# A change to a kernel

A Trainium2 kernel in raw Bass. Each change is traced through the code before it is run; then its result is given, and at the end why.

## The inputs

From the reference program:

~~~python
kernel_name = 'mk_vit_tower_d1_tok_img768_r4_37714f'
~~~

The reference program's inputs, by name, type and shape:

~~~text
x: float32 [64, 3, 112, 112]
L0_tok_ln1_g: float32 [3840]
L0_tok_ln1_b: float32 [3840]
L0_tok_w1: float32 [3840, 192]
L0_tok_b1: float32 [192]
L0_tok_ln2_g: float32 [960]
L0_tok_ln2_b: float32 [960]
L0_tok_w2: float32 [960, 192]
L0_tok_b2: float32 [192]
L0_attn_ln_g: float32 [192]
L0_attn_ln_b: float32 [192]
L0_attn_qw: float32 [192, 192]
L0_attn_qb: float32 [192]
L0_attn_kw: float32 [192, 192]
L0_attn_kb: float32 [192]
L0_attn_vw: float32 [192, 192]
L0_attn_vb: float32 [192]
L0_attn_inw: float32 [576, 192]
L0_attn_inb: float32 [576]
L0_attn_mow: float32 [192, 192]
L0_attn_mob: float32 [192]
L0_attn_ow: float32 [192, 192]
L0_attn_ob: float32 [192]
L0_ffn_norm1_w: float32 [192]
L0_ffn_norm1_b: float32 [192]
L0_ffn_qkv_w: float32 [576, 192]
L0_ffn_qkv_b: float32 [576]
L0_ffn_proj_w: float32 [192, 192]
L0_ffn_proj_b: float32 [192]
L0_ffn_norm2_w: float32 [192]
L0_ffn_norm2_b: float32 [192]
L0_ffn_w_gate: float32 [192, 8]
L0_ffn_W1: float32 [8, 192, 768]
L0_ffn_b1: float32 [8, 768]
L0_ffn_W2: float32 [8, 768, 192]
L0_ffn_b2: float32 [8, 192]
~~~

## The kernel

This version passes the check below. Parts that the changes do not touch are left out, as marked.

~~~python
from contextlib import ExitStack
import concourse.bass as bass
from concourse import mybir
F32 = mybir.dt.float32
BF16 = mybir.dt.bfloat16
I32 = mybir.dt.int32
U32 = mybir.dt.uint32
ALU = mybir.AluOpType
ACT = mybir.ActivationFunctionType
X = mybir.AxisListType.X
P = 128
B = 64
G = 7
T = G * G
D = 192
H2 = D // 2
EPS = 1e-5
CELL = 16
NC = 8
CH = 3
KC = CELL * CELL * CH // P
PATCH = 5 * CELL * CELL * CH
WAVE = PATCH // 4
NA = 7 * B
NB = 6 * B
WH = 6
WHD = D // WH
NWT = 11
POS = 66
FRONT = 0
STAT = 34
AH = 12
AHD = D // AH
NP = B // 2
E = 8
HID = 768
HC = HID // P
LOW = D - P
W1C = HID + HID // 2
ROWS = 128
NT = (2 * B * T + E * (ROWS - 1)) // ROWS
R = B * T + ROWS
DX = D + 1
NROW = E * R + ROWS
FAR = 1 << 20
TT = (T + 1) // 2
PIECES = [(q, lo, hi) for lo, hi in ((0, T - 1), (T - 1, T)) for q in range(2)]
UNIT_AT = [(1, 2, 16), (2, 1, 16), (3, 0, 32)]
C_ID = 0
C_MK = C_ID + P
C_INV = C_MK + 10
C_SIX = C_INV + 4
C_KM = C_SIX + 2
C_NH = C_KM + 6
C_EPS = C_NH + 2
C_EI = C_EPS + 2
C_VAL = C_EI + E
C_ER = C_VAL + 2
C_J = C_ER + E
C_L8 = C_J + NT
C_TRI = C_L8 + E * E
C_ROW = C_TRI + P
C_SW = C_ROW + 2 * NP
C_SC = C_SW + 6 * STAT
NCONST = C_SC + 2
def run_slots(eng, n, depth, slot, unroll=2, start=0, stop=None):
    def at(t, k, u, full):
        def item(lag):
            if not full and not 0 <= t - lag < n:
                return None
            return (t - lag, (u - lag) % unroll, k + (u - lag) // unroll)
        return item
    first = -(-(depth - 1) // unroll)
    last = n // unroll
    for t in range(start, first * unroll if stop is None else stop):
        slot(at(t, t // unroll, t % unroll, False))
    if stop is not None:
        return
    with eng.Fori(first, last) as k:
        for u in range(unroll):
            slot(at(unroll * k + u, k, u, True))
    for t in range(last * unroll, n + depth - 1):
        slot(at(t, t // unroll, t % unroll, False))
class Windows:
    def __init__(self, nc, ctx, sb, sem, A, const, ones, xnT, wqkv, colg, mowT, owT, hall, base_d, h2_d, pe1, pt1, pp, s):
        self.A = A
        self.mowR = sb("mowR", [P, H2])
        self.nc, self.const, self.xnT, self.wqkv, self.colg, self.mowT, self.owT = nc, const, xnT, wqkv, colg, mowT, owT
        self.hall, self.base_d, self.h2_d, self.pe1, self.pt1, self.pp, self.s = hall, base_d, h2_d, pe1, pt1, pp, s
        own = ExitStack()
# ... lines 91 to 105 left out
        self.stg_set, self.stg_used, self.qkv_mm, self.qkv_out, self.qkv_free = sem("stg_set"), sem("stg_used"), sem("qkv_mm"), sem("qkv_out"), sem("qkv_free")
        self.w_sc, self.w_ex, self.w_pv, self.w_o, self.o_T, self.o_out = sem("w_sc"), sem("w_ex"), sem("w_pv"), sem("w_o"), sem("o_T"), sem("o_out")
        self.so_mm, self.so_out, self.pooled, self.gelu_set, self.acc_set = sem("so_mm"), sem("so_out"), sem("pooled"), sem("gelu_set"), sem("acc_set")
        self.st3_set, self.mix_mm, self.h2_set = [sem("st3_set0"), sem("st3_set1")], sem("mix_mm"), sem("h2_set")
    def gpsimd(self, pool):
        nc = self.nc
        def add_up(item):
            if not item(0):
                return
            i = item(0)[0]
            if not isinstance(i, int) or i < NWT - 1:
                pool.wait_ge(self.w_prod, i + 2)
            if not isinstance(i, int) or i > 0:
                pool.wait_ge(self.o_T, i)
            pool.wait_ge(self.w_pv, i + 1)
            nc.gpsimd.tensor_tensor(self.ob[:], self.pv[:, :, 0], self.pv[:, :, 1], ALU.add)
            pool.drain()
            nc.gpsimd.tensor_tensor(self.ob[:], self.ob[:], self.pv[:, :, 2], ALU.add).then_inc(self.w_o, 1)
        run_slots(pool, NWT, 3, add_up)
        def mix(item):
            i, u, _ = item(0)
            if u % 2 == 0:
                pool.wait_ge(self.mix_mm, i + 1)
                pool.wait_ge(self.acc_set, i + 1)
                nc.gpsimd.tensor_copy(self.st3[0:H2, u], self.accT[:, :, bass.ds(2 * i, 2), :].rearrange("p h t b -> p h (t b)")).then_inc(self.st3_set[0], 1)
        run_slots(pool, TT, 1, mix, 4)
    def tensor(self, pe, begin):
        nc, mm = self.nc, self.nc.tensor.matmul
        pe1, pt1, pp, stg = self.pe1, self.pt1, self.pp, self.stg
# ... lines 135 to 181 left out
        run_slots(pe, NWT, 4, slot, start=1)
        pe.wait_ge(self.so_out, NWT)
        def mix(item):
            i, u, h = item(0)
            pe.wait_ge(self.st3_set[u % 2], 2 * h + u // 2 + 1)
            pe.wait_ge(self.h2_set, i + 1)
            mm(pe1[:, u, 0:D], self.st3[0:H2, u, 0], self.owT[0:H2, 0], start=True, stop=False)
            mm(pe1[:, u, 0:D], self.st3[:, u, 1], self.owT[:, 1], start=False, stop=True).then_inc(self.mix_mm, 1)
        run_slots(pe, TT, 1, mix, 4)
    def stage(self, act, i, u):
        if isinstance(i, int) and i < 2:
            act.wait_ge(self.s["tok_mm"], 25)
        else:
            act.wait_ge(self.stg_used, i - 1)
        for h in range(2):
            src = self.xnT[:, h, bass.ds(FRONT + 6 * i, 6), :].rearrange("p (w s) b -> p s w b", s=3)
            last = self.nc.scalar.activation(self.stg[0:H2, u, h].rearrange("p s (w b) -> p s w b", w=2), src, ACT.Copy)
        last.then_inc(self.stg_set, 1)
    def scalar(self, act, begin):
        nc = self.nc
        pe1, pt1, pp, gall, colg = self.pe1, self.pt1, self.pp, self.gall, self.colg
        def gelus(parts):
            act.drain()
            for a, b in parts:
                part = gall[:, :, a:b].rearrange("p h t b -> p h (t b)")
                nc.scalar.activation(part, part, ACT.Gelu).then_inc(self.gelu_set, 1)
        def qkv(i, u, s):
            if s == 0 and not (isinstance(i, int) and i < 2):
                act.wait_ge(self.qkv_free, i - 1)
            act.wait_ge(self.qkv_mm, 3 * i + s + 1)
            b = 2 * ((u + s) % 2)
            y = pp if isinstance(i, int) and i == 0 and s == 1 else pe1[:, b:b + 2]
            nc.scalar.activation(self.qkv[:, u, s].rearrange("p (n f) -> p n f", n=2), y[:, :, 0:288], ACT.Copy).then_inc(self.qkv_out, 1)
        def slot(item):
            a, b, c = item(0), item(1), item(3)
# ... lines 217 to 229 left out
            if c:
                i, u, _ = c
                act.wait_ge(self.o_T, i + 1)
                nc.scalar.activation(self.oT[:], pt1[:, :, 0:3 * P], ACT.Copy).then_inc(self.o_out, 1)
                if isinstance(i, int) and i == NWT - 1:
                    gelus(((0, 16), (16, 32), (32, 48)))
# ... lines 236 to 247 left out
        run_slots(act, NWT, 4, slot, start=1)
        gelus(((48, 66),))
        def mix(item):
            i, u, _ = item(0)
            if u % 2 == 1:
                act.wait_ge(self.mix_mm, i + 1)
                act.wait_ge(self.acc_set, i + 1)
                nc.scalar.activation(self.st3[0:H2, u], self.accT[:, :, bass.ds(2 * i, 2), :].rearrange("p h t b -> p h (t b)"), ACT.Copy).then_inc(self.st3_set[1], 1)
        run_slots(act, TT, 1, mix, 4)
    def set_ones_row(self, dve):
        self.nc.vector.memset(self.stg[H2:H2 + 1, :, 1].rearrange("p u s n -> p u (s n)"), 1.0).then_inc(self.ones_row, 1)
    def pool_tokens(self, dve, src, dst, n):
        v, xnT = self.nc.vector, self.xnT
        out = xnT[:, :, dst:dst + n, :]
        x = [xnT[:, :, src + q:src + q + 3 * n - 2:3, :] for q in range(3)]
        v.tensor_tensor(out, x[0], x[1], ALU.add)
        dve.drain()
        v.tensor_tensor(out, out, x[2], ALU.add)
        dve.drain()
        v.tensor_scalar(out, out, 1 / 3, None, ALU.mult)
    def vector(self, dve, begin):
# ... lines 269 to 273 left out
        def slot(item):
# ... lines 275 to 286 left out
            dve.drain()
            v.tensor_tensor(sc[:], sc[:], mx[:].unsqueeze(2).to_broadcast([P, 3, 3, WH]), ALU.subtract).then_inc(self.w_sc, 1)
            dve.wait_ge(self.w_ex, i + 1)
            v.tensor_reduce(mx[:], ex[:].rearrange("p a b h -> p a h b"), X, ALU.add)
# ... lines 291 to 300 left out
            last.then_inc(self.w_pv, 1)
            dve.drain().then_inc(self.qkv_free, 1)
        if begin:
            return run_slots(dve, NWT, 3, slot, stop=2)
        run_slots(dve, NWT, 3, slot, start=2)
# ... lines 306 to 321 left out
        def mix(item):
            i, u, _ = item(0)
            dve.wait_ge(self.mix_mm, i + 5)
            row = self.hall[:, bass.ds(i, 1), :].rearrange("p o d -> p (o d)")
            v.tensor_tensor(row, row, self.pe1[:, u, 0:D], ALU.add).then_inc(self.h2_set, 1)
        run_slots(dve, TT, 1, mix, 4)
    def sync(self, sp, bs_st, heads):
        for n in range(4):
            sp.wait_ge(bs_st[n], 112)
        for dst, src in ((self.mowT[:], self.A["mowT"]), (self.mowR[:], self.A["mowR"]), (self.owT[0:H2], self.A["owT"]), (self.owT[H2:H2 + 1, 1, :], self.A["ob"])):
            sp.dma_start(dst, src).then_inc(self.s["ow_ld"], 16)
        sp.dma_start(self.hall[:, 0:TT], self.base_d.rearrange("(i t) b d -> (t b) i d", t=2)).then_inc(self.s["base_ld"], 16)
        if heads:
            sp.wait_ge(self.qkv_free, NWT)
            heads.load_weights(sp)
        for g in range(5):
            sp.wait_ge(self.h2_set, 5 * g + 9)
            for q in range(2):
                dst = self.h2_d.rearrange("b (i t) d -> t b i d", t=2)[q, :, 5 * g:5 * g + 5, :]
                sp.dma_start(dst, self.hall[q * B:(q + 1) * B, 5 * g:5 * g + 5]).then_inc(self.s["h2_st"], 16)
        if not heads:
            sp.wait_ge(self.s["h2_st"], 160)
class Heads:
    def __init__(self, nc, ctx, sb, sem, A, const, ones, colg, x2, kbd, hall, h2_d, xs_d, yy_d, out, pe1, pt1, pp, s):
        self.nc, self.A, self.const, self.ones, self.colg, self.x2, self.kbd, self.hall = nc, A, const, ones, colg, x2, kbd, hall
        self.h2_d, self.xs_d, self.yy_d, self.out = h2_d, xs_d, yy_d, out
        self.pe1, self.pt1, self.pp, self.s = pe1, pt1, pp, s
        self.wqk = sb("wqk", [H2 + 1, 2, 3 * D])
        self.wproj = sb("wproj", [H2 + 1, 2, D])
        self.wgate = sb("wgate", [H2, 2, E])
        self.n2 = sb("n2", [P, 2, D])
        self.gates = sb("gates", [P, NP, 2])
        self.egs = sb("egs", [P, NP])
        self.meta = sb("meta", [1, 3, NT], I32)
        self.w1s = sb("w1s", [P, E, W1C])
        self.w2s = sb("w2s", [P, E, HC * D])
        self.b1s = sb("b1s", [P, E, HC])
        self.b2s = sb("b2s", [P, E, D])
        own = ExitStack()
        self.st = sb("st", [P, 32], to=own)
        self.bn = sb("bn", [P, 2, 6], to=own)
        self.xh2 = sb("xh2", [P, D], to=own)
        self.xT2 = sb("xT2", [H2 + 1, 2, P], to=own)
        self.qT = sb("qT", [H2, 2, P], to=own)
        self.vbd = sb("vbd", [P, 2, 6, 2 * (AHD + 1)], to=own)
        self.pm = sb("pm", [P, AH, B], to=own)
        self.mx2 = sb("mx2", [P, AH], to=own)
        self.pT = sb("pT", [P, 6, P], to=own)
        self.on = sb("on", [P, D], to=own)
        self.onT = sb("onT", [H2 + 1, 2, P], to=own)
        self.xn = sb("xn", [P, 2, D], to=own)
        self.xsrc = sb("xsrc", [P, 2, 2, DX], to=own)
        self.xnT2 = sb("xnT2", [H2, 2, P], to=own)
        self.lg = sb("lg", [P, E], to=own)
        self.m8 = sb("m8", [P, E], to=own)
        self.i8 = sb("i8", [P, E], U32, to=own)
        self.idx = sb("idx", [P, 2], to=own)
        self.oh = sb("oh", [P, 2, E], to=own)
        self.ohs = sb("ohs", [P, E], to=own)
# ... lines 381 to 384 left out
        self.zero = sb("zero", [P, DX], to=own)
# ... lines 386 to 398 left out
        self.a_var, self.a_r, self.a_x, self.a_xh, self.a_T, self.a_xT = sem("a_var"), sem("a_r"), sem("a_x"), sem("a_xh"), sem("a_T"), sem("a_xT")
        self.a_qkv, self.a_q, self.a_v, self.a_k, self.b_s, self.b_sub = sem("a_qkv"), sem("a_q"), sem("a_v"), sem("a_k"), sem("b_s"), sem("b_sub")
        self.b_ex, self.b_pT, self.b_pTo, self.b_pv, self.b_on = sem("b_ex"), sem("b_pT"), sem("b_pTo"), sem("b_pv"), sem("b_on")
        self.c_T, self.c_out, self.c_proj, self.c_var, self.c_r = sem("c_T"), sem("c_out"), sem("c_proj"), sem("c_var"), sem("c_r")
        self.c_x, self.c_xn, self.c_nT, self.d_out, self.d_lg, self.d_oh = sem("c_x"), sem("c_xn"), sem("c_nT"), sem("d_out"), sem("d_lg"), sem("d_oh")
        self.d_rank, self.d_eg, self.d_dst, self.d_src = sem("d_rank"), sem("d_eg"), sem("d_dst"), sem("d_src")
        self.h_in, self.hw_ld, self.init, self.tot, self.meta_set = sem("h_in"), sem("hw_ld"), sem("init"), sem("tot"), sem("meta_set")
        self.zero_st, self.e_T, self.e_xT, self.e_h, self.e_g = sem("zero_st"), sem("e_T"), sem("e_xT"), sem("e_h"), sem("e_g")
        self.e_y, self.e_out, self.y_free, self.dum_set = sem("e_y"), sem("e_out"), sem("y_free"), sem("dum_set")
        self.o_st, self.res_set, self.d_lgo, self.xs_used, self.o_set = sem("o_st"), sem("res_set"), sem("d_lgo"), sem("xs_used"), sem("o_set")
        self.h_ld = [sem(f"h_ld{n}") for n in range(4)]
        self.scat = [sem("scat0"), sem("scat1")]
        self.e_w = [sem("e_w0"), sem("e_w1")]
# ... lines 412 to 414 left out
    def store(self, eng, n, q):
        eng.wait_ge(self.o_set, n + 1)
        for half, lo, hi in PIECES:
            if half == q:
                dst = self.out.rearrange("(i q) t d -> q t i d", q=2)[q, lo:hi, 4 * n:4 * n + 4]
                eng.dma_start(dst, self.hall[q * B + lo:q * B + hi, 4 * n:4 * n + 4]).then_inc(self.o_st, 16)
    def zero_tails(self, eng, experts):
        for e in experts:
            at = eng.value_load(self.meta[0:1, 2, e:e + 1], min_val=0, max_val=E * R - ROWS)
            eng.dma_start(self.xs_d[bass.ds(at, ROWS)], self.zero[:]).then_inc(self.zero_st, 16)
    def gpsimd(self, pool):
        nc, st, g = self.nc, self.st, self.nc.gpsimd
        pool.wait_ge(self.init, 2)
        eps, mhalf = self.const[:, C_EPS:C_EPS + 1], self.const[:, C_NH:C_NH + 1]
        def slot(item):
            a, b, c, d = item(0), item(4), item(3), item(7)
            if a:
# ... lines 432 to 454 left out
            if d:
                for k in range(2):
                    g.indirect_dma_start(self.xs_d[:, :], bass.IndirectOffsetOnAxis(ap=self.dst[:, u, k:k + 1], axis=0),
                                         self.xsrc[:, u, k], None, bounds_check=E * R - 1, oob_is_err=False).then_inc(self.scat[u], 16)
            if b:
                g.tensor_tensor(self.xn[:, b[1]], self.xn[:, b[1]], self.n2[:, 1], ALU.add).then_inc(self.c_xn, 1)
            if c:
# ... lines 462 to 466 left out
                rows = [t[:, bass.ds(i, 1), :].rearrange("p o d -> p (o d)") for t in (self.hall, self.x2)]
                g.tensor_tensor(rows[0], rows[0], rows[1], ALU.add).then_inc(self.res_set, 1)
        run_slots(pool, NP, 8, slot)
        held = self.xdum[:, 0:1], self.xdum[:, 1:2]
        def expert(item):
            if (a := item(4)):
# ... lines 473 to 479 left out
                g.indirect_dma_start(self.yy_d[:, :], bass.IndirectOffsetOnAxis(ap=self.yix[:, u:u + 1], axis=0),
                                     self.ys[:, u], None, bounds_check=2 * NP * P - 1, oob_is_err=False).then_inc(self.e_st[u], 16)
            if (b := item(1)):
                i, u, h = b
# ... lines 484 to 489 left out
    def vector(self, dve):
        nc, v, st, const, hall, x2 = self.nc, self.nc.vector, self.st, self.const, self.hall, self.x2
        pe1, pp = self.pe1, self.pp
        dve.drain()
        v.memset(self.pm[:], 0.0)
        v.memset(self.vbd[:], 0.0)
        dve.drain()
        v.memset(self.vbd[0:T, :, :, AHD:AHD + 1], 1.0)
        v.memset(self.vbd[B:B + T, :, :, 2 * AHD + 1:2 * AHD + 2], 1.0)
        v.memset(self.acc[:], 0.0)
        v.memset(self.xT2[H2:H2 + 1, 1], 1.0)
        v.memset(self.onT[H2:H2 + 1, 1], 1.0)
        v.memset(self.zero[:], 0.0)
        dve.drain()
        v.memset(self.zero[:, D:DX], float(FAR))
        dve.drain().then_inc(self.init, 2)
        dve.drain().then_inc(self.e_T, 2)
        dve.drain().then_inc(self.y_free, 2)
        dve.drain().then_inc(self.e_g, 4)
        dve.drain().then_inc(self.xs_used, 2)
        dve.drain().then_inc(self.d_src, 1)
        dve.wait_ge(self.hw_ld, 16 * 7)
        def row(t, i):
            return t[:, bass.ds(i, 1), :].rearrange("p o d -> p (o d)")
        def slot(item):
# ... lines 515 to 525 left out
            if n0 is not None:
                dve.wait_ge(self.h_in, n0 + 1)
                v.bn_stats(self.bn[:, 0], row(hall, n0))
            if n2 is not None:
# ... lines 530 to 549 left out
                v.tensor_copy(self.idx[:], self.i8[:, 0:2])
            if n1 is not None:
                dve.wait_ge(self.a_qkv, n1 + 1)
                for m in range(2):
                    for h in range(2):
                        k = pp[0:H2, 1, h * P + m * B:h * P + m * B + T].unsqueeze(1).to_broadcast([H2, 6, T])
                        last = v.tensor_tensor(self.kbd[:, m, h], k, const[0:H2, C_KM:C_KM + 6].unsqueeze(2).to_broadcast([H2, 6, T]), ALU.mult)
                last.then_inc(self.a_k, 1)
            dve.drain()
            if n6 is not None:
                for k in range(2):
                    v.tensor_scalar(self.oh[:, k], const[:, C_EI:C_EI + E], self.idx[:, k:k + 1], const[:, C_VAL:C_VAL + 1],
                                    ALU.is_equal, ALU.mult)
# ... lines 563 to 577 left out
            if n2 is not None:
                v.tensor_tensor(self.on[:].rearrange("p (h d) -> p h d", h=AH), o[:, :, 0:AHD],
                                self.mx2[:].unsqueeze(2).to_broadcast([P, AH, AHD]), ALU.mult).then_inc(self.b_on, 1)
            if n3 is not None:
                v.bn_aggr(st[:, 6:8], self.bn[:, 1]).then_inc(self.c_var, 1)
# ... lines 583 to 594 left out
        run_slots(dve, NP, 8, slot)
        dve.drain().then_inc(self.tot, 1)
        dve.wait_ge(self.tot, 2)
        nf, mf = self.nf, self.mf
        cnt, cnt256, nt, cum = (nf[:, n] for n in range(4))
# ... lines 600 to 632 left out
        v.tensor_tensor(self.meta[:, 2, 0:E], cnt[0:1], ers[0:1], ALU.add)
        dve.drain().then_inc(self.meta_set, 1)
        dve.wait_ge(self.d_eg, NP)
        g1, g2 = self.gates[:, :, 0], self.gates[:, :, 1]
# ... lines 637 to 670 left out
    def scalar(self, act):
        nc, f, pe1, pt1, pp, colg = self.nc, self.nc.scalar.activation, self.pe1, self.pt1, self.pp, self.colg
        act.wait_ge(self.init, 2)
        def slot(item):
            n0, n1, n2, n5, n6 = (item(lag) and item(lag)[0] for lag in (0, 1, 2, 5, 6))
            if n2 is not None:
                act.wait_ge(self.b_sub, n2 + 1)
                f(self.pm[:, :, 0:T], self.pm[:, :, 0:T], ACT.Exp, scale=AHD ** -0.5).then_inc(self.b_ex, 1)
            if n1 is not None:
                act.wait_ge(self.a_qkv, n1 + 1)
                f(self.qT[:], pp[0:H2, 0, 0:2 * P].rearrange("p (h n) -> p h n", h=2), ACT.Copy).then_inc(self.a_q, 1)
            if n5 is not None:
                act.wait_ge(self.c_nT, n5 + 1)
                f(self.xnT2[:], pe1[0:H2, 3, 0:2 * P].rearrange("p (h n) -> p h n", h=2), ACT.Copy).then_inc(self.d_out, 1)
            if n2 is not None:
                act.wait_ge(self.b_pT, n2 + 1)
                f(self.pT[:, 0:4].rearrange("p h n -> p (h n)"), pe1[:, 0], ACT.Copy)
                f(self.pT[:, 4:6].rearrange("p h n -> p (h n)"), pe1[:, 1, 0:2 * P], ACT.Copy).then_inc(self.b_pTo, 1)
            if n6 is not None:
                act.wait_ge(self.d_oh, n6 + 1)
                f(self.egs[:, bass.ds(n6, 1)], self.st[:, 12:13], ACT.Exp).then_inc(self.d_eg, 1)
            if n0 is not None:
                act.wait_ge(self.a_x, n0 + 1)
                f(self.xh2[:], self.x2[:, bass.ds(n0, 1), :].rearrange("p o d -> p (o d)"), ACT.Copy, scale=self.st[:, 3:4]).then_inc(self.a_xh, 1)
                act.wait_ge(self.a_T, n0 + 1)
                for h in range(2):
# ... lines 697 to 705 left out
            if n2 is not None:
                act.wait_ge(self.c_T, n2 + 1)
                f(self.onT[0:H2], pe1[0:H2, 2, 0:2 * P].rearrange("p (h n) -> p h n", h=2), ACT.Copy).then_inc(self.c_out, 1)
            if n5 is not None:
                u = item(5)[1]
                act.wait_ge(self.c_xn, n5 + 1)
                act.wait_ge(self.scat[u], 32 * item(5)[2])
                f(self.xsrc[:, u, :, 0:D], self.xn[:, u:u + 1].to_broadcast([P, 2, D]), ACT.Copy).then_inc(self.d_src, 1)
        run_slots(act, NP, 8, slot)
        act.wait_ge(self.meta_set, 1)
        self.zero_tails(act, range(1, E, 2))
        def expert(item):
            if not (b := item(1)):
                return
            i, u, h = b
            act.wait_ge(self.e_T, i + 3)
            f(self.xsT[:], pt1[:, u, 0:2 * ROWS].rearrange("p (h n) -> p h n", h=2), ACT.Copy).then_inc(self.e_xT, 1)
        def hidden(item):
            if not (b := item(2)):
                return
            i, u, h = b
            act.wait_ge(self.e_wc, i + 1)
            act.wait_ge(self.y_free, i + 1)
            act.wait_ge(self.e_h, i + 1)
            for c in range(HC):
                last = f(self.hT[:, u, c], pe1[:, 2 * u + c % 2, (c // 2) * ROWS:(c // 2 + 1) * ROWS], ACT.Gelu, bias=self.b1[:, u, c:c + 1])
                if c % 3 == 2:
                    last.then_inc(self.e_g, 1)
        def both(item):
            hidden(item)
            expert(item)
# ... lines 737 to 746 left out
    def tensor(self, pe):
        nc, mm, T_, pe1, pt1, pp = self.nc, self.nc.tensor.matmul, self.nc.tensor.transpose, self.pe1, self.pt1, self.pp
        ident, const = self.const[:, C_ID:C_ID + P], self.const
        pe.wait_ge(self.init, 2)
        pe.wait_ge(self.hw_ld, 16 * 7)
        def slot(item):
            n0, n1, n2, n3, n5, n6 = (item(lag) and item(lag)[0] for lag in (0, 1, 2, 3, 5, 6))
            if n2 is not None:
                pe.wait_ge(self.a_q, n2 + 1)
                pe.wait_ge(self.a_k, n2 + 1)
                pe.wait_ge(self.b_on, n2)
# ... lines 758 to 762 left out
            if n1 is not None:
                pe.wait_ge(self.a_xT, n1 + 1)
                pe.wait_ge(self.a_v, n1)
                pe.wait_ge(self.a_k, n1)
                for g in range(2):
                    for m in range(2):
                        for h in range(2):
                            rows = H2 + h
                            mm(pp[0:H2, g, m * P:(m + 1) * P], self.wqk[0:rows, h, g * D + m * H2:g * D + (m + 1) * H2],
                               self.xT2[0:rows, h], start=(h == 0), stop=(h == 1))
                for h in range(2):
                    last = mm(pp[:, 0, 256:256 + D], self.xT2[0:H2 + h, h], self.wqk[0:H2 + h, h, 2 * D:3 * D], start=(h == 0), stop=(h == 1))
                last.then_inc(self.a_qkv, 1)
            if n5 is not None:
                pe.wait_ge(self.c_xn, n5 + 1)
                pe.wait_ge(self.d_lgo, n5)
                for h in range(2):
                    last = T_(pe1[0:H2, 3, h * P:(h + 1) * P], self.xn[:, item(5)[1], h * H2:(h + 1) * H2], ident)
                last.then_inc(self.c_nT, 1)
            if n2 is not None:
                pe.wait_ge(self.b_ex, n2 + 1)
                for n in range(6):
                    last = T_(pe1[:, n // 4, (n % 4) * P:(n % 4 + 1) * P], self.pm[:, 2 * n:2 * n + 2].rearrange("p h k -> p (h k)"), ident)
                last.then_inc(self.b_pT, 1)
            if n3 is not None:
                pe.wait_ge(self.c_out, n3 + 1)
                mm(pe1[:, 2, 256:256 + D], self.onT[0:H2, 0], self.wproj[0:H2, 0], start=True, stop=False)
                mm(pe1[:, 2, 256:256 + D], self.onT[:, 1], self.wproj[:, 1], start=False, stop=True).then_inc(self.c_proj, 1)
            if n5 is not None:
                pe.wait_ge(self.d_out, n5 + 1)
                for h in range(2):
                    last = mm(pe1[:, 3, 256:256 + E], self.xnT2[:, h], self.wgate[:, h], start=(h == 0), stop=(h == 1))
                last.then_inc(self.d_lg, 1)
# ... lines 796 to 809 left out
            if n6 is not None:
                pe.wait_ge(self.d_oh, n6 + 1)
                pe.wait_ge(self.d_dst, n6)
                mm(pt1[:, 1, 0:E], self.ones[:], self.acc[:], start=True, stop=False)
                mm(pt1[:, 1, 0:E], const[:, C_TRI:C_TRI + P], self.ohs[:], start=False, stop=True).then_inc(self.d_rank, 1)
            if n2 is not None:
                pe.wait_ge(self.b_on, n2 + 1)
# ... lines 817 to 820 left out
        run_slots(pe, NP, 8, slot)
        pe.wait_ge(self.tot, 1)
        mm(pe1[:, 3, 0:E], self.ones[:], self.acc[:], start=True, stop=True).then_inc(self.tot, 1)
        pe.wait_ge(self.meta_set, 1)
        def expert(item):
            if (b := item(2)):
# ... lines 827 to 829 left out
                def chunk(n):
                    return pe1[:, 2 * u + n % 2, (n // 2) * ROWS:(n // 2 + 1) * ROWS]
# ... lines 832 to 849 left out
                last.then_inc(self.e_y, 1)
        pe.wait_ge(self.ew_ld, 16 * 4)
        run_slots(pe, NT, 5, expert)
    def load_weights(self, sp):
        A = self.A
        for dst, src in ((self.wqk[0:H2], A["qkvT"]), (self.wqk[H2:H2 + 1, 1], A["qkvb"]), (self.wproj[0:H2], A["projT"]),
                         (self.wproj[H2:H2 + 1, 1], A["projb"]), (self.wgate[:], A["wgate"]), (self.n2[:, 0], A["n2"][0:1].to_broadcast([P, D])),
                         (self.n2[:, 1], A["n2"][1:2].to_broadcast([P, D]))):
            sp.dma_start(dst, src).then_inc(self.hw_ld, 16)
    def sync(self, sp):
        A, hall = self.A, self.hall
        sp.wait_ge(self.s["h2_st"], 160)
        starts = (0, NP // 16, NP // 4, NP // 2, NP)
        for g in range(4):
            for q in range(2):
                src = self.h2_d.rearrange("(i q) t d -> q t i d", q=2)[q, 0:T]
                sp.dma_start(hall[q * B:q * B + T, starts[g]:starts[g + 1]], src[:, starts[g]:starts[g + 1]]).then_inc(self.h_ld[g], 16)
        for g in range(4):
            sp.wait_ge(self.h_ld[g], 32)
            sp.drain().then_inc(self.h_in, starts[g + 1] - starts[g])
        sp.wait_ge(self.init, 2)
        sp.dma_start(self.xs_d[E * R:E * R + ROWS], self.zero[:]).then_inc(self.zero_st, 16)
        pad = self.yy_d.rearrange("(p i k) d -> p (i k) d", i=NP, k=2)[T:B]
        sp.dma_start(pad, self.zero[0:B - T, 0:D].unsqueeze(1).to_broadcast([B - T, 2 * NP, D])).then_inc(self.zero_st, 16)
        for dst, src in ((self.w1s[:], A["W1"].rearrange("e p f -> p e f")), (self.w2s[:], A["W2"].rearrange("e p c d -> p e (c d)")),
                         (self.b1s[:], A["b1"].rearrange("e p c -> p e c")),
                         (self.b2s[:].rearrange("p e d -> p (e d)"), A["b2"].rearrange("e d -> (e d)").unsqueeze(0).to_broadcast([P, E * D]))):
            sp.dma_start(dst, src).then_inc(self.ew_ld, 16)
        sp.wait_ge(self.meta_set, 1)
        self.zero_tails(sp, range(0, E, 2))
        for n in range(2):
            sp.wait_ge(self.scat[n], 16 * NP)
        sp.wait_ge(self.zero_st, 16 * (E + 2))
        sp.wait_ge(self.d_eg, NP)
        def slot(item):
            i, u, h = item(0)
            at = sp.value_load(self.meta[0:1, 1, bass.ds(i, 1)], min_val=0, max_val=E * R)
            sp.wait_ge(self.e_T, i + 1)
            sp.wait_ge(self.xs_used, i + 1)
            sp.dma_start(self.xs[:, u], self.xs_d[bass.ds(at, ROWS)]).then_inc(self.e_w[u], 16)
        run_slots(sp, NT, 1, slot)
        sp.wait_ge(self.dum_set, 1)
        for n in range(2):
            sp.wait_ge(self.e_st[n], (NT + 1 - n) // 2 * 16)
        def load(n):
            for lo, hi in ((0, B + T - 1), (B + T - 1, B + T)):
                src = self.yy_d.rearrange("(p i k) d -> p i k d", i=NP, k=2)[lo:hi, 4 * n:4 * n + 4]
                sp.dma_start(self.yl[lo:hi, n % 4], src).then_inc(self.y_ld[n % 4], 16)
        for n in range(4):
            load(n)
        for n in range(NP // 4):
            self.store(sp, n, 0)
            if n + 4 < NP // 4:
                load(n + 4)
        sp.wait_ge(self.o_st, 512)
def build(nc, A, out, stop=99):
    ctx = ExitStack()
    with ctx:
        def sem(name):
            return ctx.enter_context(nc.semaphore(name))
        def ps(name, shape):
            return ctx.enter_context(nc.psum_tensor(name, shape, F32))
        def sb(name, shape, dt=F32, to=None):
            return (to or ctx).enter_context(nc.sbuf_tensor(name, shape, dt))
        def dram(name, shape, dt=F32):
            return nc.dram_tensor(name, shape, dt, kind="Internal").ap()
# ... lines 916 to 919 left out
        const = sb("const", [P, NCONST])
        ones = sb("ones", [P, P])
        ident = const[:, C_ID:C_ID + P]
        wqkv = sb("wqkv", [H2 + 1, 2, 3 * D])
        colg = sb("colg", [H2, 2, 5])
        e2 = ExitStack()
        x2 = sb("x2", [P, NP, D], to=e2)
        kbd = sb("kbd", [H2, 2, 2, 6, T], to=e2)
        e2.close()
        xnT = sb("xnT", [H2, 2, FRONT + POS, B])
        e1 = ExitStack()
        wm = sb("wm", [P, 4, KC, D + 1], to=e1)
        ww = sb("ww", [P, 6, D + 1], to=e1)
        s1b = sb("s1b", [P, D], to=e1)
# ... lines 934 to 963 left out
        pe1 = ps("pe1", [P, 4, 512])
        pt1 = ps("pt1", [P, 2, 512])
        pp = ps("pp", [P, 2, 512])
# ... lines 967 to 981 left out
        NTOK = 25
        s = {"xh_out": xh_out, "tok_mm": tok_mm, "fold_out": fold_out, "tok_free": tok_free, "ow_ld": sem("ow_ld"), "base_ld": sem("base_ld"), "h2_st": sem("h2_st")}
        hall = sb("hall", [P, NP, D])
        mowT = sb("mowT", [P, D])
        owT = sb("owT", [H2 + 1, 2, D])
        wins = Windows(nc, ctx, sb, sem, A, const, ones, xnT, wqkv, colg, mowT, owT, hall, base_d, h2_d, pe1, pt1, pp, s) if stop >= 2 else None
        heads = Heads(nc, ctx, sb, sem, A, const, ones, colg, x2, kbd, hall, h2_d, xs_d, yy_d, out, pe1, pt1, pp, s) if stop >= 4 else None
        block = ctx.enter_context(nc.Block())
        def tile_of(r, pos):
            if pos == 3:
                return "last", 6, 14 * r + 6, 7
            i, j = (0, pos) if pos < 3 else (1, pos - 4)
            return i, 2 * j, 14 * r + 7 * i + 2 * j, 1
        eps_col = const[:, C_EPS:C_EPS + 1]
        def minus_half(n):
            return const[:, C_NH:C_NH + n]
        def back(r, pos, lag):
            if pos >= lag:
                return r, pos - lag
            return None if isinstance(r, int) and r == 0 else (r - 1, pos + 7 - lag)
        def number(tile):
            return 7 * tile[0] + tile[1]
        def is_last(tile):
            return isinstance(tile[0], int) and tile == (3, 3)
# ... lines 1006 to 1014 left out
                def at(lag, pos=pos):
                    tile = back(3, pos, lag)
                    return tile if tile[0] < 3 or tile[1] < 4 else None
# ... lines 1018 to 1026 left out
            def load_x(i, b):
                if b < 2:
                    sp.dma_start(xm[:, b].rearrange("p a c n -> p a (c n)"), A["xm"][bass.ds(i, 2)].rearrange("a p f -> p a f")).then_inc(x_ld[b], 16)
                else:
                    sp.dma_start(x6[:].rearrange("p a c n -> p (a c n)"), A["x6"][bass.ds(i, 1)].rearrange("a p f -> p (a f)")).then_inc(x_ld[2], 16)
            def load_raw(i, b):
                if b < 2:
                    for src, f0, f1 in (("xwa", 0, 8 * NA), ("xwb", 8 * NA, 8 * NA + 8 * NB)):
                        sp.dma_start(raw[:, f0:f1].rearrange("p (a f) -> p a f", a=2), A[src][bass.ds(i, 2)].rearrange("a p f -> p a f")).then_inc(raw_ld, 16)
                else:
                    for f0, f1 in ((0, 2048), (2048, 3072)):
                        sp.dma_start(raw[:, f0:f1], A["xw6"][bass.ds(i, 1), :, f0:f1].rearrange("a p f -> p (a f)")).then_inc(raw_ld, 16)
# ... lines 1039 to 1072 left out
        def _(act):
            def squares(u, b, loads, a):
                act.wait_ge(x_ld[b], loads)
                act.wait_ge(sq_free, 2 * u + a + 1)
                src = xm[:, b, a].rearrange("p c n -> p (c n)") if b < 2 else x6[:, 2 * a:2 * a + 2].rearrange("p q c n -> p (q c n)")
                nc.scalar.activation(sqt[:, 0:src.shape[1]], src, ACT.Square).then_inc(sq_half, 1)
                if a == 1:
                    act.wait_ge(wave_set, u + 1)
                    nc.scalar.activation(wsq[:, b] if b < 2 else wsq6[:], wv[:, b] if b < 2 else wv6[:], ACT.Square).then_inc(wsq_set, 1)
            def store(tile):
                _, _, t0, dt = tile_of(*tile)
                k = tile[1] % 4
                if dt == 1:
                    act.dma_start(base_d[bass.ds(t0, 2)].rearrange("t b d -> (t b) d"), bs[:, k]).then_inc(bs_st[k], 16)
                else:
                    for q in range(2):
                        act.dma_start(base_d[bass.ds(t0 + q * dt, 1)].rearrange("t b d -> (t b) d"),
                                      bs[q * B:(q + 1) * B, k]).then_inc(bs_st[k], 16)
            def put_T(tile):
                n = number(tile)
                _, _, t0, dt = tile_of(*tile)
                act.wait_ge(xh_T, n + 1)
                for h in range(2):
                    src = pt1[0:H2, tile[1] % 2, h * P:(h + 1) * P].rearrange("p (t b) -> p t b", t=2)
                    for q in range(1 if dt == 1 else 2):
                        dst = xnT[:, h, bass.ds(FRONT + t0 + q * dt, 3 - dt if dt == 1 else 1), :]
                        last = nc.scalar.activation(dst, src if dt == 1 else src[:, q:q + 1, :], ACT.Identity,
                                                    bias=colg[:, h, 1:2], scale=colg[:, h, 0:1])
                last.then_inc(xh_out, 1)
            def stats(idx, b):
                act.wait_ge(stat_mm, idx + 1)
                nc.scalar.activation(rs[0:STAT, b], pp[0:STAT, 0, 0:NB], ACT.Copy)
                nc.scalar.activation(rs[B:B + STAT, b], pp[0:STAT, 0, B:NA], ACT.Copy).then_inc(stat_out, 1)
            def fold():
                act.wait_ge(fold_mm, 1)
                for h in range(2):
                    rows = slice(0, H2 + h)
                    nc.scalar.activation(wqkv[rows, h, 0:2 * D], pp[rows, h, 0:2 * D], ACT.Copy)
                    nc.scalar.activation(wqkv[rows, h, 2 * D:3 * D], pe1[rows, 0, h * D:(h + 1) * D], ACT.Copy).then_inc(fold_out, 1)
            act.wait_ge(w_ld, 16 * 3)
            act.wait_ge(rs_set, 1)
# ... lines 1114 to 1116 left out
            def slot(at):
# ... lines 1118 to 1133 left out
                if (tile := at(2)) and not is_last(tile):
                    n, k = number(tile), tile[1] % 4
                    act.wait_ge(bs_set, n + 1)
                    nc.scalar.activation(xh[:, k], xh[:, k], ACT.Copy, scale=st1[:, k, 11:12]).then_inc(xh_set, 1)
                    store(tile)
                if (tile := at(3)) and not is_last(tile):
# ... lines 1140 to 1149 left out
        def _(pool):
            nc.gpsimd.memset(ones[:], 1.0).then_inc(ones_set, 1)
            nc.gpsimd.memset(rs[:], 0.0).then_inc(rs_set, 1)
            def add_squares(u, b, a):
                pool.wait_ge(sq_half, 2 * u + a + 1)
# ... lines 1155 to 1168 left out
            def root(n, k):
                pool.wait_ge(var_set, n + 1)
                nc.gpsimd.tensor_tensor(st1[:, k, 12:14], st1[:, k, 4:6], minus_half(2), ALU.pow).then_inc(var_r, 1)
            def roots(n, k):
                st = st1[:, k]
# ... lines 1174 to 1347 left out
            def biases():
                pe.wait_ge(sums_set, 1)
                row = [ident[0:2, n:n + 1].to_broadcast([2, P]) for n in range(2)]
                mm(pp[:, 0, 256:256 + D], row[1], sums[:, 0], start=True, stop=False)
                mm(pp[:, 0, 256:256 + D], row[1], sums[:, 1], start=False, stop=False)
                for n in range(2):
                    mm(pp[:, 0, 256:256 + D], ones[0:1, :], trow[0:1, n], start=False, stop=(n == 1))
                mm(pp[:, 1, 0:D], row[0], sums[:, 0], start=True, stop=True)
                mm(pp[:, 1, 256:256 + D], row[0], sums[:, 1], start=True, stop=True).then_inc(bias_mm, 1)
# ... lines 1357 to 1373 left out
                def cell(q, c):
                    if b == 2:
                        return x6[:, q, c]
                    n0 = (j0 + q % 2) * B
                    return xm[:, b, q // 2, c, n0:n0 + P]
                def cell_squares(q):
                    if b == 2:
                        return sq6[:, q]
                    n0 = (j0 + q % 2) * B
                    return sqs[:, b, q // 2, n0:n0 + P]
                def wave(rows, col, q):
                    if b == 2:
                        return col[:, q * P:(q + 1) * P]
                    n0 = (q // 2) * NA + (j0 + q % 2) * B if q < 4 else 2 * NA + (q - 4) * NB + j0 * B
                    return rows[:, b, n0:n0 + P]
                def unit_stats():
                    u, idx = unit[0], unit[2]
                    pe.wait_ge(sqs_set, u + 1)
                    pe.wait_ge(wsq_set, u + 1)
                    out, w = pp[0:STAT, 0], const[:, C_SW:C_SC].rearrange("p (a m) -> p a m", m=STAT)
                    for a in range(2):
                        mm(out[:, 0:NA], w[:, a], sqs[:, b, a], start=(a == 0), stop=False, skip_group_check=True)
                    for a in range(2):
                        mm(out[:, 0:NA], w[:, 2 + a], wsq[:, b, a * NA:(a + 1) * NA], start=False, stop=False, skip_group_check=True)
                    for a in range(2):
                        last = mm(out[:, 0:NB], w[:, 4 + a], wsq[:, b, 2 * NA + a * NB:2 * NA + (a + 1) * NB], start=False, stop=(a == 1), skip_group_check=True)
                    last.then_inc(stat_mm, 1)
# ... lines 1401 to 1432 left out
            def transpose(tile):
                n = number(tile)
                pe.wait_ge(xh_set, n + 1)
                older = back(tile[0], tile[1], (1, 3, 2, 2, 2, 2, 2)[tile[1]])
                if older:
                    pe.wait_ge(xh_out, number(older) + 1)
                for h in range(2):
                    last = nc.tensor.transpose(pt1[0:H2, tile[1] % 2, h * P:(h + 1) * P],
                                               xh[:, tile[1] % 4, h * H2:(h + 1) * H2], ident)
                last.then_inc(xh_T, 1)
# ... lines 1443 to 1475 left out
    rows = np.ascontiguousarray(m.transpose(0, 2, 3, 1, 4))
# ... lines 1477 to 1481 left out
    both = np.concatenate([low[:, :, :, 0:NC - 1], low[:, :, :, 1:NC]], 1)
# ... lines 1483 to 1492 left out
    def main_rows(a):
        n = a.shape[1]
        a = a.reshape(16, 16, 5, CH, n)
        out = []
        for s in (1, 2, 3, 4, 0):
            t = a[:, :, s]
            if s == 0:
                t = np.roll(t, (8, 8), (0, 1))
            t = t.reshape(2, 8, 2, 4, 2, CH, n).transpose(0, 2, 1, 3, 4, 5, 6)
            out.append(t.reshape(P, KC, n))
        return np.ascontiguousarray(np.stack(out, 1))
# ... lines 1504 to 1524 left out
    def halves(a):
        return np.ascontiguousarray(a.reshape(2, H2, -1).transpose(1, 0, 2))
# ... lines 1527 to 1584 left out
def kernel(**inputs):
    import numpy as np
    import concourse.bacc as bacc
    from concourse.bass_utils import run_bass_kernel_spmd
    nc = bacc.Bacc("TRN2", target_bir_lowering=False, num_devices=1)
    arrays = lay_out(inputs)
    aps = {n: nc.dram_tensor(f"in_{n}", a.shape, mybir.dt.from_np(a.dtype), kind="ExternalInput").ap() for n, a in arrays.items()}
    out = nc.dram_tensor("out", (B, T, D), F32, kind="ExternalOutput").ap()
    build(nc, aps, out)
    r = run_bass_kernel_spmd(nc, [{f"in_{n}": a for n, a in arrays.items()}], core_ids=[0])
    return r.results[0]["out"]
~~~

## The check

Each version is built for the chip and then run in the instruction-level simulator with its race detector on. The run must end, and the outputs must be finite and agree with the reference within bounds. A version can fail by a data race, a semaphore race, a deadlock, NaN or inf, wrong values, a read of memory that it has not written, or a refusal by the build. The simulator fills memory that was never written with NaN and refuses most reads of bytes that still belong to an earlier tile.

## Change 1, to the kernel above

~~~diff
--- before.py
+++ after.py
@@ -122,6 +122,9 @@
             pool.drain()
             nc.gpsimd.tensor_tensor(self.ob[:], self.ob[:], self.pv[:, :, 2], ALU.add).then_inc(self.w_o, 1)
         run_slots(pool, NWT, 3, add_up)
+        if self.pads:
+            pool.wait_ge(self.qkv_free, NWT)
+            self.pads(pool)
         def mix(item):
             i, u, _ = item(0)
             if u % 2 == 0:
@@ -333,6 +336,7 @@
         sp.dma_start(self.hall[:, 0:TT], self.base_d.rearrange("(i t) b d -> (t b) i d", t=2)).then_inc(self.s["base_ld"], 16)
         if heads:
             sp.wait_ge(self.qkv_free, NWT)
+            sp.wait_ge(heads.pad_set, 3)
             heads.load_weights(sp)
         for g in range(5):
             sp.wait_ge(self.h2_set, 5 * g + 9)
@@ -346,9 +350,9 @@
         self.nc, self.A, self.const, self.ones, self.colg, self.x2, self.kbd, self.hall = nc, A, const, ones, colg, x2, kbd, hall
         self.h2_d, self.xs_d, self.yy_d, self.out = h2_d, xs_d, yy_d, out
         self.pe1, self.pt1, self.pp, self.s = pe1, pt1, pp, s
-        self.wqk = sb("wqk", [H2 + 1, 2, 3 * D])
-        self.wproj = sb("wproj", [H2 + 1, 2, D])
-        self.wgate = sb("wgate", [H2, 2, E])
+        self.wqk = sb("wqk", [P, 2, 3 * D])
+        self.wproj = sb("wproj", [P, 2, D])
+        self.wgate = sb("wgate", [P, 2, E])
         self.n2 = sb("n2", [P, 2, D])
         self.gates = sb("gates", [P, NP, 2])
         self.egs = sb("egs", [P, NP])
@@ -361,17 +365,17 @@
         self.st = sb("st", [P, 32], to=own)
         self.bn = sb("bn", [P, 2, 6], to=own)
         self.xh2 = sb("xh2", [P, D], to=own)
-        self.xT2 = sb("xT2", [H2 + 1, 2, P], to=own)
-        self.qT = sb("qT", [H2, 2, P], to=own)
+        self.xT2 = sb("xT2", [P, 2, P], to=own)
+        self.qT = sb("qT", [P, 2, P], to=own)
         self.vbd = sb("vbd", [P, 2, 6, 2 * (AHD + 1)], to=own)
         self.pm = sb("pm", [P, AH, B], to=own)
         self.mx2 = sb("mx2", [P, AH], to=own)
         self.pT = sb("pT", [P, 6, P], to=own)
         self.on = sb("on", [P, D], to=own)
-        self.onT = sb("onT", [H2 + 1, 2, P], to=own)
+        self.onT = sb("onT", [P, 2, P], to=own)
         self.xn = sb("xn", [P, 2, D], to=own)
         self.xsrc = sb("xsrc", [P, 2, 2, DX], to=own)
-        self.xnT2 = sb("xnT2", [H2, 2, P], to=own)
+        self.xnT2 = sb("xnT2", [P, 2, P], to=own)
         self.lg = sb("lg", [P, E], to=own)
         self.m8 = sb("m8", [P, E], to=own)
         self.i8 = sb("i8", [P, E], U32, to=own)
@@ -402,7 +406,7 @@
         self.c_T, self.c_out, self.c_proj, self.c_var, self.c_r = sem("c_T"), sem("c_out"), sem("c_proj"), sem("c_var"), sem("c_r")
         self.c_x, self.c_xn, self.c_nT, self.d_out, self.d_lg, self.d_oh = sem("c_x"), sem("c_xn"), sem("c_nT"), sem("d_out"), sem("d_lg"), sem("d_oh")
         self.d_rank, self.d_eg, self.d_dst, self.d_src = sem("d_rank"), sem("d_eg"), sem("d_dst"), sem("d_src")
-        self.h_in, self.hw_ld, self.init, self.tot, self.meta_set = sem("h_in"), sem("hw_ld"), sem("init"), sem("tot"), sem("meta_set")
+        self.pad_set, self.h_in, self.hw_ld, self.init, self.tot, self.meta_set = sem("pad_set"), sem("h_in"), sem("hw_ld"), sem("init"), sem("tot"), sem("meta_set")
         self.zero_st, self.e_T, self.e_xT, self.e_h, self.e_g = sem("zero_st"), sem("e_T"), sem("e_xT"), sem("e_h"), sem("e_g")
         self.e_y, self.e_out, self.y_free, self.dum_set = sem("e_y"), sem("e_out"), sem("y_free"), sem("dum_set")
         self.o_st, self.res_set, self.d_lgo, self.xs_used, self.o_set = sem("o_st"), sem("res_set"), sem("d_lgo"), sem("xs_used"), sem("o_set")
@@ -422,6 +426,9 @@
         for e in experts:
             at = eng.value_load(self.meta[0:1, 2, e:e + 1], min_val=0, max_val=E * R - ROWS)
             eng.dma_start(self.xs_d[bass.ds(at, ROWS)], self.zero[:]).then_inc(self.zero_st, 16)
+    def pads(self, pool):
+        for t in (self.wqk, self.wproj, self.wgate):
+            self.nc.gpsimd.memset(t[H2:P].rearrange("p a f -> p (a f)"), 0.0).then_inc(self.pad_set, 1)
     def gpsimd(self, pool):
         nc, st, g = self.nc, self.st, self.nc.gpsimd
         pool.wait_ge(self.init, 2)
@@ -497,9 +504,13 @@
         v.memset(self.vbd[0:T, :, :, AHD:AHD + 1], 1.0)
         v.memset(self.vbd[B:B + T, :, :, 2 * AHD + 1:2 * AHD + 2], 1.0)
         v.memset(self.acc[:], 0.0)
+        for t in (self.xT2, self.onT, self.qT, self.xnT2):
+            v.memset(t[H2:P].rearrange("p a n -> p (a n)"), 0.0)
+        v.memset(self.kbd[H2:P].rearrange("p m h g t -> p (m h g t)"), 0.0)
+        v.memset(self.zero[:], 0.0)
+        dve.drain()
         v.memset(self.xT2[H2:H2 + 1, 1], 1.0)
         v.memset(self.onT[H2:H2 + 1, 1], 1.0)
-        v.memset(self.zero[:], 0.0)
         dve.drain()
         v.memset(self.zero[:, D:DX], float(FAR))
         dve.drain().then_inc(self.init, 2)
@@ -553,7 +564,7 @@
                 for m in range(2):
                     for h in range(2):
                         k = pp[0:H2, 1, h * P + m * B:h * P + m * B + T].unsqueeze(1).to_broadcast([H2, 6, T])
-                        last = v.tensor_tensor(self.kbd[:, m, h], k, const[0:H2, C_KM:C_KM + 6].unsqueeze(2).to_broadcast([H2, 6, T]), ALU.mult)
+                        last = v.tensor_tensor(self.kbd[0:H2, m, h], k, const[0:H2, C_KM:C_KM + 6].unsqueeze(2).to_broadcast([H2, 6, T]), ALU.mult)
                 last.then_inc(self.a_k, 1)
             dve.drain()
             if n6 is not None:
@@ -678,10 +689,10 @@
                 f(self.pm[:, :, 0:T], self.pm[:, :, 0:T], ACT.Exp, scale=AHD ** -0.5).then_inc(self.b_ex, 1)
             if n1 is not None:
                 act.wait_ge(self.a_qkv, n1 + 1)
-                f(self.qT[:], pp[0:H2, 0, 0:2 * P].rearrange("p (h n) -> p h n", h=2), ACT.Copy).then_inc(self.a_q, 1)
+                f(self.qT[0:H2], pp[0:H2, 0, 0:2 * P].rearrange("p (h n) -> p h n", h=2), ACT.Copy).then_inc(self.a_q, 1)
             if n5 is not None:
                 act.wait_ge(self.c_nT, n5 + 1)
-                f(self.xnT2[:], pe1[0:H2, 3, 0:2 * P].rearrange("p (h n) -> p h n", h=2), ACT.Copy).then_inc(self.d_out, 1)
+                f(self.xnT2[0:H2], pe1[0:H2, 3, 0:2 * P].rearrange("p (h n) -> p h n", h=2), ACT.Copy).then_inc(self.d_out, 1)
             if n2 is not None:
                 act.wait_ge(self.b_pT, n2 + 1)
                 f(self.pT[:, 0:4].rearrange("p h n -> p (h n)"), pe1[:, 0], ACT.Copy)
@@ -767,11 +778,10 @@
                 for g in range(2):
                     for m in range(2):
                         for h in range(2):
-                            rows = H2 + h
-                            mm(pp[0:H2, g, m * P:(m + 1) * P], self.wqk[0:rows, h, g * D + m * H2:g * D + (m + 1) * H2],
-                               self.xT2[0:rows, h], start=(h == 0), stop=(h == 1))
+                            mm(pp[0:H2, g, m * P:(m + 1) * P], self.wqk[:, h, g * D + m * H2:g * D + (m + 1) * H2],
+                               self.xT2[:, h], start=(h == 0), stop=(h == 1))
                 for h in range(2):
-                    last = mm(pp[:, 0, 256:256 + D], self.xT2[0:H2 + h, h], self.wqk[0:H2 + h, h, 2 * D:3 * D], start=(h == 0), stop=(h == 1))
+                    last = mm(pp[:, 0, 256:256 + D], self.xT2[:, h], self.wqk[:, h, 2 * D:3 * D], start=(h == 0), stop=(h == 1))
                 last.then_inc(self.a_qkv, 1)
             if n5 is not None:
                 pe.wait_ge(self.c_xn, n5 + 1)
@@ -786,7 +796,7 @@
                 last.then_inc(self.b_pT, 1)
             if n3 is not None:
                 pe.wait_ge(self.c_out, n3 + 1)
-                mm(pe1[:, 2, 256:256 + D], self.onT[0:H2, 0], self.wproj[0:H2, 0], start=True, stop=False)
+                mm(pe1[:, 2, 256:256 + D], self.onT[:, 0], self.wproj[:, 0], start=True, stop=False)
                 mm(pe1[:, 2, 256:256 + D], self.onT[:, 1], self.wproj[:, 1], start=False, stop=True).then_inc(self.c_proj, 1)
             if n5 is not None:
                 pe.wait_ge(self.d_out, n5 + 1)
@@ -853,7 +863,7 @@
     def load_weights(self, sp):
         A = self.A
         for dst, src in ((self.wqk[0:H2], A["qkvT"]), (self.wqk[H2:H2 + 1, 1], A["qkvb"]), (self.wproj[0:H2], A["projT"]),
-                         (self.wproj[H2:H2 + 1, 1], A["projb"]), (self.wgate[:], A["wgate"]), (self.n2[:, 0], A["n2"][0:1].to_broadcast([P, D])),
+                         (self.wproj[H2:H2 + 1, 1], A["projb"]), (self.wgate[0:H2], A["wgate"]), (self.n2[:, 0], A["n2"][0:1].to_broadcast([P, D])),
                          (self.n2[:, 1], A["n2"][1:2].to_broadcast([P, D]))):
             sp.dma_start(dst, src).then_inc(self.hw_ld, 16)
     def sync(self, sp):
@@ -924,7 +934,7 @@
         colg = sb("colg", [H2, 2, 5])
         e2 = ExitStack()
         x2 = sb("x2", [P, NP, D], to=e2)
-        kbd = sb("kbd", [H2, 2, 2, 6, T], to=e2)
+        kbd = sb("kbd", [P, 2, 2, 6, T], to=e2)
         e2.close()
         xnT = sb("xnT", [H2, 2, FRONT + POS, B])
         e1 = ExitStack()
@@ -986,6 +996,8 @@
         owT = sb("owT", [H2 + 1, 2, D])
         wins = Windows(nc, ctx, sb, sem, A, const, ones, xnT, wqkv, colg, mowT, owT, hall, base_d, h2_d, pe1, pt1, pp, s) if stop >= 2 else None
         heads = Heads(nc, ctx, sb, sem, A, const, ones, colg, x2, kbd, hall, h2_d, xs_d, yy_d, out, pe1, pt1, pp, s) if stop >= 4 else None
+        if wins:
+            wins.pads = heads.pads if heads else None
         block = ctx.enter_context(nc.Block())
         def tile_of(r, pos):
             if pos == 3:
~~~

### Trace

1. Hunks in order.
- `Windows.gpsimd`: after `add_up`, Pool waits `qkv_free >= 11` and runs `pads`.
- `Windows.sync`: SP waits `pad_set >= 3` before `load_weights`.
- `wqk`, `wproj`, `wgate`, `xT2`, `qT`, `onT`, `xnT2` grow to 128 partitions; free shapes are unchanged.
- New semaphore `pad_set`.
- `Heads.pads`: three GpSimd memsets of partitions 96..127 of `wqk`, `wproj`, `wgate`, each +1 on `pad_set`.
- `Heads.vector`: zero memsets of partitions 96..127 of `xT2`, `onT`, `qT`, `xnT2`, `kbd`; the `zero` memset moves up; a new drain precedes the ones rows.
- Writes of `kbd`, `qT`, `xnT2` restricted to `[0:H2]`.
- QKV and proj matmuls contract over 128 rows.
- `wgate` load goes to `[0:H2]`; `kbd` grows to P partitions.
- `wins.pads` is set in `build`.

2. Space and addresses. Only partition counts grow, and an allocation reserves its bytes on all 128 partitions, so every address stays. One semaphore is added; the total cannot be formed from the printed lines, and the roughly 100 visible names sit under the 256 on the core, of which some are reserved.

3. Can the new waits deadlock? `qkv_free` gets +1 from `dve.drain().then_inc(self.qkv_free, 1)` per DVE slot item, 11 in all; SP already waits for `NWT` = 11 on it. DVE item 10 depends on Pool at most through `add_up`, whose items 0..10 are all issued before the new wait. Pool's last `add_up` waits `w_pv >= 11`, incremented one line above the `qkv_free` drain, so 11 arrives right after. Pool then gives `pad_set` 1, 2, 3. SP waits for 3, then issues seven loads to `hw_ld` = 112. Pool's `mix` waits on `mix_mm` and `acc_set`, neither of which depends on the loads in a way that points back before `pads`. No cycle forms, and 3 can only be met by all three memsets.

4. Pool memsets against the weight DMAs. The memset of `wqk[96:128]` covers row 96, which `self.wqk[H2:H2 + 1, 1]` later fills with the bias. `sp.wait_ge(heads.pad_set, 3)` puts the DMA issue after memset completion; the same holds for `wproj`. PE reads after `pe.wait_ge(self.hw_ld, 16 * 7)`, which follows the DMAs, which follow `pad_set`, so the padding rows reach PE through that chain. The three memsets touch different tensors and need no mutual order. Operands: SBUF, fp32, start partition 96, 32 partitions, dim 0 carries the partitions, and `(a f)` merges contiguous dims.

5. Do the Pool memsets land on bytes Windows still uses? `wqk` is allocated on `ctx` after the Windows `own` stack; the wait on `qkv_free` before `load_weights` suggests that it overlays Windows buffers (lines 91 to 105 are left out). The DMAs already write rows 0..96 of these bytes behind `qkv_free >= 11`. Pool now writes rows 96..127 behind the same value, at the same free offsets. The candidates released by that semaphore, `qkv` and its kin, are read by DVE before the drain that increments it. One neighbour needs care: the last `add_up` instruction writes `ob` and reads `pv` with no drain before the memsets. Pool instructions are not a completion barrier, so an overlay of `wqk` on `ob` or `pv` would race. But SP's DMA in the passing version is gated only on `qkv_free`, which comes before Pool's last `add_up` is known complete, so rows 0..95 of `wqk` cannot overlay 128-partition `ob` or `pv` without a race there; the byte ranges are therefore disjoint. A Windows tensor living only on high partitions is not shown.

6. DVE memsets at the head of `Heads.vector`. The `own` tiles `xT2`, `onT`, `qT`, `xnT2` are written here for rows 96..127. `pm`, `vbd`, `acc`, `zero` and row 96 of `xT2`, `onT` were already written at this point. `qT` and `xnT2` are newly written this early; before, their first writers were ACT after `act.wait_ge(self.init, 2)`. DVE has by now waited `mix_mm >= i + 5` for i = 24, that is 29 = 4 + 25, the last PE mix, which reads `st3` and `owT`. That covers PE; ACT and Pool copies for items up to 24 were needed by PE through `st3_set`. Is any copy still open? `mix_mm` must start at 4 credits for the constant 29 to hold, and each PE item i waits `st3_set[u % 2] >= 2h + u//2 + 1`, so all 25 copies complete before `mix_mm` = 29. Windows readers are finished; only the `h2_st` DMAs remain, and they read `hall`, a `ctx` tensor.

7. `kbd` is allocated on `e2`, closed, and `xnT` follows, so `xnT` overlays `x2` and `kbd`. Bytes per partition: `x2` 32·192·4 = 24576; `kbd` 2·2·6·49·4 = 4704, ending at 29280; `xnT` 2·66·64·4 = 33792. So `kbd` lies within `xnT`'s bytes, but `xnT` has only 96 partitions and the new memset writes 96..127, which `xnT` never touches. The `e1` tensors start after `xnT`, beyond 33792. Rows 0..95 are written as before. This closes twice over, since step 6 also has Windows complete.

8. Same-engine order on DVE. The zero memsets of `xT2[96:128]` and `onT[96:128]` overlap the 1.0 memsets of row 96; the new `dve.drain()` separates them. `zero[:]` is two drains ahead of `zero[:, D:DX]`. `init` fires from a drain after all of them, and PE waits `init >= 2`.

9. Values. QK, h = 0: row 96 of `wqk[:, 0]` and `xT2[:, 0]` is 0, rows 97..127 are 0 on both sides. h = 1: row 96 is bias times 1.0. Sums match the old ones, and both sides of every padded row are written, so no NaN times zero arises. V and proj are alike, with `onT[0:H2]` written by ACT. The gate matmul `self.xnT2[:, h], self.wgate[:, h]` now has K = 128 on both operands, both padded. `start` flags and PSUM outputs are unchanged.

10. Left out: the score matmuls (758 to 762) that read `qT` and `kbd`, and ACT's `xT2` writes (697 to 705). Both score operands grew together and both are zero-padded. `xT2` had 97 rows against 96-row sources, so its write had to be sliced already.

11. Later overlays. Expert buffers reusing `own` bytes come after the slot loops; the padding is read only inside those loops, by matmuls whose waits are unchanged.

12. Weighing. No fault is certain or shown possible. The riskiest new access is Pool's memset of `wqk[H2:P]` on bytes possibly shared with Windows buffers, closed by `pool.wait_ge(self.qkv_free, NWT)`, with `sp.wait_ge(heads.pad_set, 3)` ordering the bias loads after it. The forecast is a pass.

Verdict before the run: it passes the check (chance of passing: 80 in 100).

### Result

The version failed with a data race.

~~~text
RaceCondition: Serialization hazard (Pool instruction with Q7 core 6 writing SBUF partitions 96-111 then Pool instruction with Q7 core 0 writing SBUF partitions 96-111): the earlier instruction is Pool instruction #315 and engine Pool is only synchronized with Pool instructions through #314 when the current instruction issues; two Q7 cores both reading, or both writing, the same 16 SBUF partitions at the same time can corrupt data and hang the Pool engine (seen on trn2 hardware). Make the Pool engine wait for the earlier instruction's completion before it issues the current one.
Earlier instruction:
I-2091 :  PL TensorTensor out=[dt.float32@ob_set:[[576, 128], [1, 576]]] in=[dt.float32@ob_set:[[576, 128], [1, 576]], dt.float32@pv_set+384:[[1728, 128], [576, 3], [1, 192]]] op=AluOpType.add  update:S[w_o]++1
Current instruction:
I-2093 :  PL Memset wait:S[qkv_free]>=11 out=[dt.float32@wqk_set+110592:[[1152, 32], [1, 1152]]] mode=Const constant=0  update:S[pad_set]++1
~~~

## Trying a fix

The earlier instruction is `add_up`'s last add: it writes `ob` on 128 partitions, so partitions 96-111 belong to Q7 core 6. The current one is the first memset in `pads`, on `wqk[H2:P]`. Cores are counted from the operand's start partition, 96, so core 0 takes the same partitions. The bytes need not overlap. Step 5 noted the missing drain but asked only about overlapping bytes. `qkv_free >= 11` follows DVE's `w_pv` work, not Pool's `w_o` increment, so Pool is synchronized only through #314 while the add is #315. The inserted `self.pads(pool)` set this off. A repair can complete the add before the first memset. A drain there needs no count of `w_o`. The three memsets share one core mapping, and the `st3` copies write partitions 0-95, so neither repeats the slip.

~~~diff
--- before.py
+++ after.py
@@ -125,4 +125,5 @@
         if self.pads:
             pool.wait_ge(self.qkv_free, NWT)
+            pool.drain()
             self.pads(pool)
         def mix(item):
~~~

The drain completes `add_up`'s last add before core 0 starts on partitions 96-111. It waits only for Pool's own issued work, so it adds no cycle and no semaphore count. The return to a full-width mapping in `Heads.gpsimd` follows `init`, which follows `mix_mm`, `st3_set[0]` and Pool's last `st3` copy, issued after the memsets. What remains is a hidden fault in a left-out line, such as a high-partition tensor under the new padding; a pass is likely. Chance of passing: 82 in 100.

The patched version passed the check.

The run confirms that one drain between the last `add_up` add and `pads` removes the race, and that the three memsets pass without drains between them; the patched version was not run on a chip. It cures the fault and keeps the whole change. It gives up only the overlap of that add with the first memset. The first Pool instructions after the `init` wait in `Heads.gpsimd` are left out, so that they return to a full-width mapping is presumed; the run reported no hazard there.

## Why change 1 failed

The rule comes from the message: two Q7 cores must not both write, or both read, the same 16 partitions at once, even in different tensors. The Trainium skill's "GPSIMD Engine Reference" adds that consecutive Pool instructions are no barrier between cores. Before the change, the add was followed on Pool by the copy into `st3[0:H2, u]`, which starts at partition 0, so likely no partition changed core. The message reports corruption and hangs on trn2.

The trace in hindsight. Step 5 reached the pair: "the last `add_up` instruction writes `ob` and reads `pv` with no drain before the memsets". It then closed on "the byte ranges are therefore disjoint". That assumed without checking that unordered Pool instructions conflict only through shared bytes, and it leaned on the passing version's DMA, which involves no Pool core on those partitions.

The printed code showed a memset starting at partition 96 behind a write to all of `self.ob[:]`, with no drain and no wait on `w_o`. The allocation of `ob` is left out, so its 128 partitions could only be presumed before the run. Step 4 recorded "start partition 96, 32 partitions" but tested only legality. Its claim that the memsets "need no mutual order" argued from different tensors alone; it holds because all three start at partition 96 and so share one core mapping, and the patched version passed with no drain between them.

Step 12 took `pool.wait_ge(self.qkv_free, NWT)` to close the risk of the new memset, but that wait orders it after DVE, not after Pool's own write. The counts in steps 6 and 7 (29, 24576, 4704, 29280, 33792) hold.

To carry over. When two GpSimd compute instructions both write, or both read, the same partitions but start at different partitions, so that different Q7 cores serve them, check that the earlier one is complete before the later one issues, by a drain or a wait that follows its completion. A memset of `t[H2:P]` after a write from partition 0 is one case. Disjoint tensors do not close the question, and a wait on another engine's semaphore closes it only if that increment itself comes after the earlier instruction's completion.
